# A change to a kernel

A Trainium2 kernel in raw Bass. Each change is traced through the code before it is run; then its result is given, and at the end why.

## The inputs

From the reference program:

~~~python
kernel_name = 'mk_decoder_postln_d4_seqx_r4_2deed3'
~~~

The reference program's inputs, by name, type and shape:

~~~text
x: float32 [4, 1024, 256]
ctx_1024: float32 [4, 77, 256]
fside_BxS2_0: float32 [4, 77]
L0_attn_W_qkv: float32 [768, 256]
L0_attn_b_qkv: float32 [768]
L0_attn_W_proj: float32 [256, 256]
L0_attn_b_proj: float32 [256]
L0_attn_s_act_qkv: float32 []
L0_attn_zp_act_qkv: float32 []
L0_attn_s_w_qkv: float32 [768]
L0_attn_zp_w_qkv: float32 [768]
L0_attn_s_attn: float32 []
L0_attn_zp_attn: float32 []
L0_attn_s_act_proj: float32 []
L0_attn_zp_act_proj: float32 []
L0_attn_s_w_proj: float32 [256]
L0_attn_zp_w_proj: float32 [256]
L0_xattn_Wq: float32 [256, 256]
L0_xattn_Wk: float32 [256, 256]
L0_xattn_Wv: float32 [256, 256]
L0_xattn_Wo: float32 [256, 256]
L0_ffn_wg: float32 [256, 8]
L0_ffn_w_gate: float32 [8, 256, 1024]
L0_ffn_w_down: float32 [8, 1024, 256]
L1_attn_Wq: float32 [256, 256]
L1_attn_bq: float32 [256]
L1_attn_Wk: float32 [256, 256]
L1_attn_bk: float32 [256]
L1_attn_Wv: float32 [256, 256]
L1_attn_bv: float32 [256]
L1_attn_q_scale: float32 [16]
L1_attn_q_bias: float32 [16]
L1_attn_k_scale: float32 [16]
L1_attn_k_bias: float32 [16]
L1_attn_v_scale: float32 [16]
L1_attn_v_bias: float32 [16]
L1_attn_Wo: float32 [256, 256]
L1_attn_bo: float32 [256]
L1_ffn_wqkv: float32 [2, 256, 1536]
L1_ffn_q_scale: float32 [2, 64]
L1_ffn_k_scale: float32 [2, 64]
L1_ffn_wo: float32 [2, 512, 256]
L1_ffn_ln_g: float32 [2, 256]
L1_ffn_ln_b: float32 [2, 256]
L1_ffn_w1: float32 [2, 256, 1364]
L1_ffn_b1: float32 [2, 1364]
L1_ffn_w2: float32 [2, 682, 256]
L1_ffn_b2: float32 [2, 256]
L2_attn_norm_w: float32 [256]
L2_attn_in_proj_w: float32 [1024, 256]
L2_attn_conv_w: float32 [512, 1, 4]
L2_attn_conv_b: float32 [512]
L2_attn_x_proj_w: float32 [96, 512]
L2_attn_dt_proj_w: float32 [512, 64]
L2_attn_dt_proj_b: float32 [512]
L2_attn_A_log: float32 [512, 16]
L2_attn_D: float32 [512]
L2_attn_out_proj_w: float32 [256, 512]
L2_xattn_W: float32 [256, 512]
L2_xattn_b: float32 [256]
L2_ffn_W_fc: float32 [1024, 256]
L2_ffn_W_proj: float32 [256, 1024]
L3_attn_Wq: float32 [256, 256]
L3_attn_bq: float32 [256]
L3_attn_Wk: float32 [256, 64]
L3_attn_bk: float32 [64]
L3_attn_Wv: float32 [256, 64]
L3_attn_bv: float32 [64]
L3_attn_Wc: float32 [64, 64]
L3_attn_We: float32 [64, 64]
L3_attn_Wo: float32 [256, 256]
L3_attn_bo: float32 [256]
L3_attn_gamma: float32 [256]
L3_attn_beta: float32 [256]
L3_xattn_Wq: float32 [256, 256]
L3_xattn_Wkv: float32 [256, 512]
L3_xattn_Wout: float32 [256, 256]
L3_xattn_bout: float32 [256]
L3_ffn_w_queries: float32 [256, 256]
L3_ffn_keys: float32 [4, 128, 2, 32]
L3_ffn_down_embed: float32 [4096, 256]
L3_ffn_up_embed: float32 [4096, 256]
L3_ffn_w_gate: float32 [512, 256]
L3_ffn_w_up: float32 [512, 256]
L3_ffn_w_down: float32 [256, 512]
~~~

## The kernel

This version passes the check below. Parts that the changes do not touch are left out, as marked.

~~~python
from contextlib import ExitStack, contextmanager
import concourse.bass as bass
from concourse import mybir
F32 = mybir.dt.float32
BF16 = mybir.dt.bfloat16
U32 = mybir.dt.uint32
ALU = mybir.AluOpType
ACT = mybir.ActivationFunctionType
AX = mybir.AxisListType
P = 128
BATCH, SEQ, DIM = 4, 1024, 256
TOKENS = BATCH * SEQ
CTX = 77
# ... lines 14 to 16 left out
HEADS, HEAD = 16, 16
SLOT = 32
PACK = P // SLOT
HGS = HEADS // PACK
PADDED = HEADS * SLOT
TILES = SEQ // P
FAR = -float(2 ** 60)
# ... lines 24 to 36 left out
def step(nc, names):
    with ExitStack() as ctx:
        sems = [ctx.enter_context(nc.semaphore(n)) for n in names.split()]
        with nc.Block() as block:
            yield (block, *sems)
        nums = sorted(s.num for s in sems)
        start = 0
        for n in range(len(nums)):
            if n + 1 == len(nums) or nums[n + 1] != nums[n] + 1:
                nc.sync.sem_clear(range(nums[start], nums[n] + 1))
                start = n + 1
        nc.all_engine_barrier(sem_only=True)
# ... lines 49 to 55 left out
def load(nc, pairs):
    with step(nc, "loaded") as (block, loaded):
        @block.sync
        def _(sp):
            for dst, src in pairs:
                sp.dma_start(dst, src).then_inc(loaded, 16)
            sp.wait_ge(loaded, 16 * len(pairs))
# ... lines 63 to 76 left out
def add_norm(chip, toks, psum, product=None, ready=None, bias=None, affine=None, keeps=1.0, beside=None):
# ... lines 78 to 84 left out
    with step(nc, "y_ready sum_ready mean_ready centred squares_ready var_ready root_ready inverse_ready rstd_ready dve_step beside_step") as (
# ... lines 86 to 119 left out
        def _(act):
            for r in range(rounds):
                for g in range(n):
                    for c in range(FC):
                        act.wait_ge(centred, FC * (r * n + g) + c + 1)
                        nc.scalar.activation(sq[:, g, c, :], z[:, g, c, :], ACT.Square).then_inc(squares_ready, 1)
                for g in range(n):
                    act.wait_ge(var_ready, r * n + g + 1)
                    nc.scalar.activation(root[:, g, :], rstd_ps(g)[:, 0:per], ACT.Sqrt, bias=chip.eps[:, 0:1]).then_inc(root_ready, 1)
# ... lines 129 to 171 left out
PARTS = 3
PAIRS = [(0, 0), (0, 1), (0, 2), (1, 0), (1, 1), (2, 0)]
STACK = len(PAIRS) * HEAD
HALF_HEADS = P // HEAD
HALVES = SEQ // GROUP
PER_HALF = GROUP // P
def stack_parts(nc, sp, scratch, parts, stack, tokens, which, m, written, stacked, at):
# ... lines 179 to 181 left out
    for n, pair in enumerate(PAIRS):
        sp.dma_start(stack[n * HEAD:(n + 1) * HEAD, m * HALF_HEADS:(m + 1) * HALF_HEADS, 0:tokens],
                     scratch[pair[which], m * P:(m + 1) * P, 0:tokens].rearrange("(h r) t -> r h t", r=HEAD)).then_inc(stacked, 16)
def split_attention(chip, mode, params, key_bias=None, norm=None, quant=None):
    nc, io = chip.nc, chip.io
    w, wo, b_qk, v_bias, bo = params
    quantised, normed, causal, cross = (mode == m for m in ("quant", "normed", "causal", "cross"))
    own, context, maxed = not cross, cross or causal, not quantised
    extra = PARTS if cross or quantised else 0
    max_row = STACK + extra
    rows = max_row + (PARTS if maxed else 0)
    scale = quant[:, 3:4] if quantised else HEAD ** -0.5
    sides = 2 if own else 1
    blocks = [(t, m) for m in range(2) for t in range(sides)]
    kinds = (1 if context else 0) + (HALVES if own else 0)
    def items(half):
        out = [(None, 0)] if context else []
        if own:
# ... lines 200 to 203 left out
    last_slot = {(g, half): n for n, (g, half, _, _) in enumerate(slots)}
    diagonal = lambda half, kt: causal and kt is not None and kt >= PER_HALF * half
    def first_pass(g):
        out = []
        for qt in range(TILES):
            if context:
                out.append((qt, None, None))
            if own:
# ... lines 212 to 215 left out
    def prepare(m, nx):
        out = [("stage", m, nx)] + ([("contexts", m, nx)] if context else [])
# ... lines 218 to 220 left out
        out += [("vproj", m, nx, j) for j in range(HALVES)] if own else []
# ... lines 222 to 230 left out
    def main_order(has_next):
        order, due = [], {}
        sums_after, normal_after, at_once = (2, 4, 2 if maxed else 1) if own else (1, 2, len(prepare(0, 0)))
        for n, (g, half, kt, off) in enumerate(slots):
# ... lines 235 to 238 left out
            jobs = first_pass(target) if maxed and (not nx or has_next) else []
            spread = max(1, per_group - 3)
            share = jobs[len(jobs) * s // spread:len(jobs) * (s + 1) // spread] if s < spread else []
            take = lambda: [ahead.pop(0) for _ in range(min(at_once, len(ahead))) if s or cross]
# ... lines 243 to 260 left out
    first_order = prepare(0, 1) + (maxima(0, 1, first_pass(0)) + [("turn", 0, 1)] if maxed else [])
    with ExitStack() as ctx:
        sb = lambda name, shape, dt=F32: ctx.enter_context(sbuf(nc, name, shape, dt))
        q_stack = sb("query_stack", [rows, HEADS, SEQ], BF16)
        ot = sb("heads_out", [P, HGS, SEQ])
        probs = sb("probs", [P, 2, 2, 2, GROUP])
        parts = sb("parts", [P, PARTS, SEQ], BF16)
        raws = HALVES if cross else 1
        raw_out = sb("raw_out", [P, raws, GROUP])
        inverse = sb("inverse", [P, raws, PER_HALF * PACK])
        wide_inverse = sb("wide_inverse", [P, raws, PER_HALF * PACK, SLOT])
        stage = chip.z
        room = chip.sq[:, :, :, :].rearrange("p n c t -> p n (c t)")
        features = sb("features", [P, sides, SEQ])[:, :, :] if normed else room
        squares = wide_root = room
        scratch = [nc.dram_tensor(f"{mode}_parts_{t}", (PARTS, DIM, SEQ), BF16).ap() for t in range(2)]
        if own:
            k_stack = sb("key_stack", [rows, HEADS, SEQ], BF16)
            v = sb("head_values", [P, TILES, HEADS, SLOT])
        if maxed:
            row_max = sb("row_max", [P, PACK, TILES, kinds])
            top = sb("top", [P, PACK, TILES])
            top_parts = sb("top_parts", [P, PARTS, PACK, TILES], BF16)
            top_rows = sb("top_rows", [PARTS * PACK * TILES, P], BF16)
            top_dram = nc.dram_tensor(f"{mode}_top", (PARTS, PACK, SEQ), BF16).ap()
        if context:
            keys_c = sb("context_keys", [rows, HEADS, BATCH * CTX], BF16) if cross else None
            context_parts = nc.dram_tensor(f"{mode}_context_parts", (PARTS, DIM, BATCH * CTX), BF16).ap()
            keys_now = sb("context_keys_now", [rows, HEADS, CTX], BF16)
            values_c = sb("context_values", [CTX, BATCH, HEADS, HEAD])
            values_now = sb("context_values_now", [CTX, HEADS, SLOT])
# ... lines 292 to 308 stand in the diff
                    then(nc.vector.tensor_copy(zero, quant[:, 2:3]))
                    then(nc.vector.memset(row, 0.0))
                    for p in range(PARTS):
                        then(nc.vector.tensor_copy(zero_bf, zero))
                        then(nc.vector.tensor_tensor(zero, zero, zero_bf, ALU.subtract))
                        then(nc.vector.scalar_tensor_tensor(out=row, in0=zero_bf, scalar=chip.c(C_PARTROW + p, 1), in1=row,
                                                            op0=ALU.mult, op1=ALU.add))
                    then(nc.vector.tensor_scalar(k_stack[STACK:rows, :, :], k_stack[STACK:rows, :, :], row[STACK:rows, :], None, ALU.mult))
        if context:
            context_stacks(chip, mode, params, key_bias, ot, parts, context_parts, keys_c, values_c)
        def attend(order, b, b_next, s_ps, r_ps, o_ps):
            place = {}
            for step_ in order:
                place[step_] = sum(1 for other in place if other[0] == step_[0])
            ring = {step_: r for r, step_ in enumerate(s for s in order if s[0] in ring_kinds)}
            turns = place
            prepared = [(s[1], s[2]) for s in order if s[0] == "project" and s[3:] == (0, 0)]
            batch_of = lambda nx: b_next if nx else b
            quick = b is None or cross
            raw_index = lambda step_: HALVES * step_[1] + step_[2]
            heads_of = lambda m: slice(m * HALF_HEADS, (m + 1) * HALF_HEADS)
            old_slots = HGS // 2 * per_group
            with step(nc, "staged now_ready keys_loaded squares_ready v_squares v_summed roots_ready inverse_ready root_wide affine_ready v_scaled v_done "
                          "parts_ready written stacked_0 stacked_1 ring_ready ring_read top_ready top_written top_loaded scores_ready scores_raw "
                          "scores_read probs_ready outputs_added raw_ready wide_ready dve_step pool_step") as (
# ... lines 334 to 358 left out
                def _(pe):
# ... lines 360 to 364 left out
                    def stacks_ready(g, nx):
                        m = g * PACK // HALF_HEADS
                        if (m, nx) in prepared:
                            pe.wait_ge(stacked[m], 16 * len(PAIRS) * sides)
                            if context:
                                k = prepared.index((m, nx)) + 1
                                pe.wait_ge(now_ready, (2 if cross else 1) * k)
                                if not cross:
                                    pe.wait_ge(keys_loaded, 16 * len(PAIRS) * k)
                    for step_ in order:
# ... lines 375 to 405 left out
                        elif kind == "max":
# ... lines 407 to 411 left out
                            for i_ in heads:
                                h = PACK * g + i_
                                lhs = q_stack[0:max_row, h, qt * P:(qt + 1) * P]
                                if i is None:
                                    last = nc.tensor.matmul(out[:, i_ * CTX:(i_ + 1) * CTX], lhs, keys_now[0:max_row, h, :], start=True, stop=True)
                                else:
                                    cols = min(GROUP, (qt + 1) * P - j * GROUP) if causal else GROUP
                                    edge = causal and j == qt // PER_HALF
                                    last = nc.tensor.matmul(out[:, 0:cols], lhs, k_stack[0:max_row, h, j * GROUP:j * GROUP + cols],
# ... lines 421 to 429 left out
                        elif kind == "scores":
# ... lines 431 to 439 left out
                            for i in range(2):
                                h = PACK * g + 2 * pair + i
                                k_rows = CTX if kt is None else P
                                keys = keys_now[0:rows, h, :] if kt is None else k_stack[0:rows, h, kt * P:(kt + 1) * P]
                                out = s_ps[0:k_rows, 2 * (e % 2) + i, :]
                                edge = diagonal(half, kt)
                                last = nc.tensor.matmul(out[:, off:GROUP], keys, q_stack[0:rows, h, half * GROUP + off:(half + 1) * GROUP],
# ... lines 447 to 450 left out
                        elif kind == "values":
# ... lines 452 to 456 left out
                            if own and n == old_slots:
# ... lines 458 to 462 left out
                            for i in range(PACK):
                                h = PACK * g + i
                                vals = values_now[:, h, :] if kt is None else v[:, kt, h, :]
# ... lines 466 to 548 left out
                def _(dve):
                    then = in_order(dve, dve_step)
                    tt, ts, copy = nc.vector.tensor_tensor, nc.vector.tensor_scalar, nc.vector.tensor_copy
                    for step_ in order:
# ... lines 553 to 603 left out
                        elif kind == "max":
                            _, g, nx, qt, i, j = step_
                            if i is None:
                                nc.vector.reduce_max(row_max[:, :, qt, 0], src[:, 0:PACK * CTX].rearrange("p (i n) -> p i n", i=PACK),
                                                     AX.X).then_inc(ring_read, 1)
                            else:
                                cols = min(GROUP, (qt + 1) * P - j * GROUP) if causal else GROUP
                                at = j + kinds - HALVES
                                nc.vector.reduce_max(row_max[:, i, qt, at:at + 1], src[:, 0:cols], AX.X).then_inc(ring_read, 1)
                        elif kind == "turn":
                            if r:
                                dve.wait_ge(ring_read, r)
                            then(nc.vector.reduce_max(top[:, :, :], row_max[:, :, :, :], AX.X))
# ... lines 617 to 648 left out
                def _(pool):
                    then = in_order(pool, pool_step)
                    tt, copy = nc.gpsimd.tensor_tensor, nc.gpsimd.tensor_copy
                    for step_ in order:
                        kind = step_[0]
                        if kind == "contexts":
# ... lines 655 to 659 left out
                            if cross:
                                copy(keys_now[:, own_heads, :], keys_c[:, own_heads, bass.ds(batch_of(nx) * CTX, CTX)]).then_inc(now_ready, 1)
                            copy(values_now[:, own_heads, 0:HEAD], values_c[:, bass.ds(batch_of(nx), 1), own_heads, :].rearrange("p o h d -> p (o h) d")).then_inc(now_ready, 1)
# ... lines 663 to 672 left out
                def _(sp):
                    for step_ in order:
                        kind = step_[0]
                        if kind == "contexts" and not cross:
# ... lines 677 to 679 left out
                            for n, pair in enumerate(PAIRS):
                                source = context_parts[pair[1], m * P:(m + 1) * P, bass.ds(batch_of(nx) * CTX, CTX)]
                                sp.dma_start(keys_now[n * HEAD:(n + 1) * HEAD, heads_of(m), :], source.rearrange("(h r) t -> r h t", r=HEAD)).then_inc(keys_loaded, 16)
                        elif kind == "split":
# ... lines 684 to 688 left out
                            stack_parts(nc, sp, scratch[t], parts[:, :, :], k_stack if t else q_stack, SEQ, t, m, written, stacked[m], 16 * PARTS * count)
                        elif kind == "turn":
# ... lines 691 to 694 left out
                            sp.dma_start(q_stack[max_row:rows, PACK * g:PACK * (g + 1), :], top_dram).then_inc(top_loaded, 16)
                    for m, nx in prepared:
                        sp.wait_ge(stacked[m], 16 * len(PAIRS) * sides)
                    if context and not cross:
# ... lines 699 to 714 left out
def context_stacks(chip, mode, params, key_bias, f, parts, scratch, keys_c, values_c):
# ... lines 716 to 718 left out
    with banks(nc, "context_psum", [P, 2 + BATCH, GROUP], F32) as ps, step(
# ... lines 720 to 723 left out
        def _(pe):
            for m in range(FC):
                for c in range(FC):
                    last = nc.tensor.matmul(ps[:, m, 0:width], w[:, 1, c, m * P:(m + 1) * P], chip.ctx_t[:, c, :], start=(c == 0), stop=(c == FC - 1))
                last.then_inc(projected, 1)
            for b in range(BATCH):
                for c in range(FC):
                    last = nc.tensor.matmul(ps[0:CTX, 2 + b, 0:DIM], chip.ctx_t[:, c, b * CTX:(b + 1) * CTX], w[:, 2, c, :], start=(c == 0), stop=(c == FC - 1))
                last.then_inc(projected, 1)
        @block.scalar
        def _(act):
            for m in range(FC):
                act.wait_ge(projected, m + 1)
                nc.scalar.activation(f[:, m, 0:width], ps[:, m, 0:width], ACT.Copy).then_inc(features_ready, 1)
            for b in range(BATCH):
                act.wait_ge(projected, FC + b + 1)
                nc.scalar.activation(values_c[:, b, :, :], ps[0:CTX, 2 + b, 0:DIM].rearrange("p (h d) -> p h d", d=HEAD), ACT.Copy).then_inc(values_ready, 1)
            act.wait_ge(values_ready, BATCH)
        @block.vector
        def _(dve):
# ... lines 744 to 749 left out
            for n, (src, dst, ready) in enumerate(jobs):
# ... lines 751 to 760 left out
        def _(sp):
            if key_bias is not None:
# ... lines 763 to 766 left out
                for h in range(HEADS):
                    sp.dma_start(keys_c[STACK:STACK + PARTS, h, :], at).then_inc(stacked, 16)
            for m in range(FC):
                sp.wait_ge(parts_ready, m + 1)
                own_parts = parts[:, :, m * width:(m + 1) * width]
                if keys_c is not None:
                    stack_parts(nc, sp, scratch, own_parts, keys_c, width, 1, m, written, stacked, 16 * PARTS * m)
# ... lines 774 to 777 left out
            if keys_c is not None:
# ... lines 779 to 792 left out
def quantised_attention(chip):
    nc, io = chip.nc, chip.io
    with ExitStack() as ctx:
        sb = lambda name, shape: ctx.enter_context(sbuf(nc, name, shape, F32))
        params = load_split(chip, ctx, "L0_attn")
        w, wo, b_qk, _, _ = params
# ... lines 799 to 801 left out
        with ExitStack() as early:
# ... lines 803 to 811 left out
            with step(nc, "dve_step") as (block, dve_step):
# ... lines 813 to 842 left out
def cross_attention(chip):
    nc, io = chip.nc, chip.io
    with ExitStack() as ctx:
# ... lines 846 to 848 left out
        split_attention(chip, "cross", params, key_bias=key_bias[:, :])
def normed_attention(chip):
    nc, io = chip.nc, chip.io
    with ExitStack() as ctx:
        sb = lambda name, shape: ctx.enter_context(sbuf(nc, name, shape, F32))
        params = load_split(chip, ctx, "L1_attn")
        w, _, b_qk, v_bias, _ = params
# ... lines 856 to 859 left out
        with banks(nc, "bias_means", [P, 2 * FC], F32) as mean_ps, step(nc, "means_ready dve_step") as (block, means_ready, dve_step):
            @block.tensor
            def _(pe):
                nc.tensor.matmul(mean_ps[:, :], chip.c(C_HEADMEAN), b_qk[:, :, :].rearrange("p t m -> p (t m)"),
                                 start=True, stop=True).then_inc(means_ready, 1)
# ... lines 865 to 886 left out
def linear_attention(chip):
    nc, io = chip.nc, chip.io
    with ExitStack() as ctx:
# ... lines 890 to 902 left out
        with step(nc, "set_") as (block, set_):
            @block.vector
            def _(dve):
                nc.vector.tensor_scalar(bq[:, 1, :], bq[:, 0, :], 1.0, None, ALU.add).then_inc(set_, 1)
                nc.vector.memset(k_rows[:, :, :, :], 0.0).then_inc(set_, 1)
                nc.vector.memset(v_rows[:, :, :, HEAD + 1:], 0.0).then_inc(set_, 1)
                nc.vector.memset(v_rows[:, :, :, HEAD:HEAD + 1], 1.0).then_inc(set_, 1)
                dve.wait_ge(set_, 4)
# ... lines 911 to 916 left out
def linear_features(chip, b, wq, bq, wkv, bkv, wc, wk, wkv_up, q_f, k_f, k_rows, v_rows):
# ... lines 918 to 922 left out
    rows = [(2 + j, k_rows[:, PER_HALF * j:PER_HALF * (j + 1), :, 0:HEAD], 0.0, 1.0) for j in range(HALVES)]
    jobs = queries[:4] + keys + rows + queries[4:]
    with ExitStack() as ctx:
# ... lines 926 to 929 left out
        def source(n):
            bank = ps[:, jobs[n][0], :]
            if jobs[n] in rows:
                return bank.rearrange("p (t s h d) -> p t s h d", t=PER_HALF, s=2, h=KV_HEADS)[:, :, 0, :, :]
            return bank
        def lower(n):
            buf = low[:, n % 3, :]
            if jobs[n] in rows:
                return buf[:, 0:GROUP // 2].rearrange("p (t h d) -> p t h d", t=PER_HALF, h=KV_HEADS)
            return buf
        with step(nc, "down_ready kv_ready latents_ready latents_copied projected rows_copied low_ready exps_ready features_ready") as (
# ... lines 941 to 969 left out
            def _(act):
# ... lines 971 to 979 left out
                for j in range(HALVES):
                    act.wait_ge(features_ready, jobs.index(rows[j]) + 1)
# ... lines 982 to 998 left out
def linear_chunks(chip, q_f, k_f, k_rows, v_rows, ot):
    nc = chip.nc
    with ExitStack() as ctx:
# ... lines 1002 to 1011 left out
        own = lambda g: slice(SLOT * g, SLOT * g + HEAD)
        with step(nc, "products_ready masked_ready state_summed state_ready out_ready raw_ready sums_ready inverse_ready wide_ready spread_ready out_done dve_step") as (
# ... lines 1014 to 1016 left out
            def _(pe):
                def products(c):
                    for g in range(KV_HEADS):
# ... lines 1020 to 1022 left out
                        nc.tensor.matmul(product_ps[:, n % 3, :].rearrange("p (r t) -> p r t", r=REPEAT), k_f[own(g), chunk(c)], q_f[own(g), :, chunk(c)],
# ... lines 1024 to 1113 left out
def context_mlp(chip):
    nc, io = chip.nc, chip.io
    with ExitStack() as ctx:
        rows = ctx.enter_context(sbuf(nc, "context_rows", [CTX, BATCH, DIM], F32))
# ... lines 1118 to 1120 left out
        load(nc, [(rows[:, :, :], io["ctx"].rearrange("(b s) d -> s b d", b=BATCH))])
        halves = SEQ // GROUP
        with nc.Fori(0, BATCH) as b:
            tok = lambda j: bass.ds(b * SEQ + j * GROUP, GROUP)
            with banks(nc, "hidden_psum", [P, 2, GROUP], F32) as ps, step(nc, "staged products_ready hidden_ready") as (
                    block, staged, products_ready, hidden_ready):
                @block.vector
                def _(dve):
                    nc.vector.tensor_copy(stage[:, :, :], chip.ctx_t[:, :, bass.ds(b * CTX, CTX)]).then_inc(staged, 1)
                    nc.vector.tensor_copy(stage_rows[:, 0, :], rows[:, bass.ds(b, 1), :].rearrange("p o d -> p (o d)")).then_inc(staged, 1)
                    dve.wait_ge(staged, 2)
                @block.tensor
                def _(pe):
                    pe.wait_ge(staged, 2)
                    for j in range(halves):
                        for c in range(FC):
                            last = nc.tensor.matmul(ps[0:CTX, j, :], stage[:, c, :], chip.xt[:, c, tok(j)], start=(c == 0), stop=(c == FC - 1))
                        last.then_inc(products_ready, 1)
                @block.scalar
                def _(act):
                    for j in range(halves):
                        act.wait_ge(products_ready, j + 1)
                        nc.scalar.activation(h[:, j, :], ps[0:CTX, j, :], ACT.Gelu_apprx_tanh).then_inc(hidden_ready, 1)
            with banks(nc, "norm_psum", [P, 8, GROUP], F32) as norm_ps:
                add_norm(chip, [tok(j) for j in range(halves)], norm_ps, product=(stage_rows, lambda j, k: h[:, j, :]))
def concat_context(chip):
    nc, io = chip.nc, chip.io
    with ExitStack() as ctx:
# ... lines 1149 to 1155 left out
        with banks(nc, "shift_psum", [P, FC, BATCH], F32) as ps, step(nc, "sums_ready shift_ready dve_step") as (block, sums_ready, shift_ready, dve_step):
            @block.vector
            def _(dve):
                nc.vector.reduce_sum(sums[:, :, :], chip.ctx_t[:, :, :].rearrange("p c (b s) -> p c b s", b=BATCH), AX.X).then_inc(sums_ready, 1)
                dve.wait_ge(shift_ready, FC)
                then = in_order(dve, dve_step)
                for c in range(FC):
                    then(nc.vector.tensor_scalar(shift[:, :, c], ps[:, c, :], 1.0 / CTX, bias[:, c:c + 1], ALU.mult, ALU.add))
            @block.tensor
            def _(pe):
                pe.wait_ge(sums_ready, 1)
                for c in range(FC):
                    for k in range(FC):
                        last = nc.tensor.matmul(ps[:, c, :], w[:, FC + k, c * P:(c + 1) * P], sums[:, k, :], start=(k == 0), stop=(k == FC - 1))
                    last.then_inc(shift_ready, 1)
        with nc.Fori(0, BATCH) as b:
            with step(nc, "staged") as (block, staged):
                @block.vector
                def _(dve):
                    nc.vector.tensor_copy(shift_b[:, :], shift[:, bass.ds(b, 1), :].rearrange("p o c -> p (o c)")).then_inc(staged, 1)
                    dve.wait_ge(staged, 1)
# ... lines 1177 to 1179 left out
def spiking_ffn(chip):
# ... lines 1181 to 1184 left out
    with ExitStack() as ctx:
# ... lines 1186 to 1193 left out
        def group(now, following):
            with step(nc, "h_ready relu_ready squared y_ready y_taken dve_step") as (block, h_ready, relu_ready, squared, y_ready, y_taken, dve_step):
# ... lines 1196 to 1213 left out
                    def _(act):
                        for n in range(ic):
                            act.wait_ge(h_ready, n + 1)
                            nc.scalar.activation(h[:, n, :], h_ps[:, n % 2, :], ACT.Relu).then_inc(relu_ready, 1)
                            act.wait_ge(relu_ready, n + 1)
                            nc.scalar.activation(h[:, n, :], h[:, n, :], ACT.Square).then_inc(squared, 1)
# ... lines 1220 to 1242 left out
TOKEN_TILES = TOKENS // P
ROUND_EXPERTS = 4
def token_rows(chip, rows, logits=None, gate_w=None):
    nc = chip.nc
    per = GROUP // P
    with ExitStack() as ctx:
# ... lines 1249 to 1251 left out
        with nc.Fori(0, GROUPS) as g, step(nc, "staged turned logits_ready copied") as (block, staged, turned, logits_ready, copied):
            @block.vector
            def _(dve):
                nc.vector.tensor_copy(stage[:, :, :], chip.xt[:, :, group_slice(g)]).then_inc(staged, 1)
                if logits is not None:
                    dve.wait_ge(logits_ready, 1)
                    nc.vector.tensor_copy(logits[:, bass.ds(g * per, per), :], logit_ps[:, :, :]).then_inc(copied, 1)
# ... lines 1259 to 1272 left out
            def _(act):
                act.wait_ge(turned, 1)
                nc.scalar.activation(rows[:, bass.ds(g * per, per), :], turn_ps[:, :, :], ACT.Copy).then_inc(copied, 1)
def route(chip, logits, place, scatter_to, gates):
    nc = chip.nc
    E, N = EXPERTS, TOKEN_TILES
    with ExitStack() as ctx:
# ... lines 1280 to 1293 left out
        with step(nc, "hot_ready counts_ready shifted exps_ready dve_step") as (block, hot_ready, counts_ready, shifted, exps_ready, dve_step):
            @block.vector
            def _(dve):
                then = in_order(dve, dve_step)
                tt, ts = nc.vector.tensor_tensor, nc.vector.tensor_scalar
                for k in range(2):
# ... lines 1300 to 1307 left out
                    if k == 0:
                        then(ts(rest[:, :, :], hot[:, 0, :, :], FAR, None, ALU.mult))
# ... lines 1310 to 1348 left out
            def _(act):
                act.wait_ge(shifted, 2)
                nc.scalar.activation(ex[:, :, :], work[:, :, :], ACT.Exp).then_inc(exps_ready, 1)
                nc.scalar.activation(small[:, 2, :], small[:, 1, :], ACT.Exp).then_inc(exps_ready, 1)
            @block.tensor
            def _(pe):
                for k in range(2):
                    pe.wait_ge(hot_ready, k + 1)
                    nc.tensor.matmul(ps[:, 0, k, :, :], chip.c(C_BEFORE), hot[:, k, :, :], start=True, stop=True)
                    last = nc.tensor.matmul(ps[:, 1, k, :, :], chip.c(C_ONES), hot[:, k, :, :], start=True, stop=True)
                last.then_inc(counts_ready, 1)
def expert_ffn(chip):
# ... lines 1361 to 1365 left out
    with ExitStack() as ctx:
# ... lines 1367 to 1369 left out
        with ExitStack() as early:
            rows = early.enter_context(sbuf(nc, "rows", [P, TOKEN_TILES, DIM], F32))
# ... lines 1372 to 1377 left out
            with step(nc, "cleared") as (block, cleared):
                @block.gpsimd
                def _(pool):
                    nc.gpsimd.memset(zeros[:, :], 0.0).then_inc(cleared, 1)
                @block.sync
                def _(sp):
                    sp.wait_ge(cleared, 1)
                    for n in range(whole.shape[0]):
                        sp.dma_start(whole[n], zeros[:, :]).then_inc(zeroed, 16)
            token_rows(chip, rows, logits, gate_w)
            route(chip, logits, place, scatter_to, gates)
            scattered = chip.keep_semaphore("scattered")
            with nc.Block() as block:
                @block.gpsimd
                def _(pool):
                    pool.wait_ge(zeroed, 16 * whole.shape[0])
                    for t in range(TOKEN_TILES):
                        for k in range(2):
                            nc.gpsimd.indirect_dma_start(
                                out=dispatched, out_offset=bass.IndirectOffsetOnAxis(ap=scatter_to[:, k, t:t + 1], axis=0),
                                in_=rows[:, t, :], in_offset=None, bounds_check=slots - 1, oob_is_err=False).then_inc(scattered, 16)
                    pool.wait_ge(scattered, 16 * 2 * TOKEN_TILES)
        with ExitStack() as mid:
# ... lines 1401 to 1410 left out
            with nc.Fori(0, EXPERTS // ROUND_EXPERTS) as round_, step(
# ... lines 1412 to 1468 left out
                def _(act):
                    for m in range(ROUND_EXPERTS * parts * ic):
                        if m >= ic and m % ic == 0:
                            act.wait_ge(y_ready, m // ic * per)
                        act.wait_ge(h_ready, m + 1)
                        nc.scalar.activation(h[:, m % ic, :], h_ps[:, m % 4, :], ACT.Gelu).then_inc(hidden_ready, 1)
# ... lines 1475 to 1490 left out
def combine(chip, ctx, produced, place, gates):
# ... lines 1492 to 1496 left out
    at = sb("place_now", [P, tiles, 2], U32)
# ... lines 1498 to 1503 left out
            def _(pool):
                nc.gpsimd.tensor_copy(at[:, :, :].rearrange("p t k -> p k t"), place[:, :, bass.ds(g * tiles, tiles)]).then_inc(staged, 1)
                pool.wait_ge(staged, 1)
                for t in range(tiles):
                    for k in range(2):
                        nc.gpsimd.indirect_dma_start(out=got[:, t, k, :], out_offset=None, in_=produced,
                                                     in_offset=bass.IndirectOffsetOnAxis(ap=at[:, t, k:k + 1], axis=0)).then_inc(gathered[t], 16)
        return program
    def mix(g, more):
        with step(nc, "mixed_ready turned dve_step") as (block, mixed_ready, turned, dve_step):
            @block.vector
            def _(dve):
                then = in_order(dve, dve_step)
                then(nc.vector.tensor_copy(gate[:, :, :], gates[:, :, bass.ds(g * tiles, tiles)]))
                for t in range(tiles):
                    dve.wait_ge(gathered[t], 32 * g + 32)
                    then(nc.vector.tensor_scalar(mixed[:, t, :], got[:, t, 0, :], gate[:, 0, t:t + 1], None, ALU.mult))
                    nc.vector.scalar_tensor_tensor(out=mixed[:, t, :], in0=got[:, t, 1, :], scalar=gate[:, 1, t:t + 1], in1=mixed[:, t, :],
                                                   op0=ALU.mult, op1=ALU.add).then_inc(mixed_ready, 1)
            @block.tensor
            def _(pe):
                per = tiles // 2
                for t in range(tiles):
                    pe.wait_ge(mixed_ready, t + 1)
                    for c in range(FC):
                        last = nc.tensor.transpose(ps[:, 4 * (t // per) + c, (t % per) * P:(t % per + 1) * P], mixed[:, t, c * P:(c + 1) * P], chip.c(C_ID))
                last.then_inc(turned, 1)
        add_norm(chip, [bass.ds((g * 2 + i) * GROUP, GROUP) for i in range(2)], ps, ready=lambda i, c: ps[:, 4 * i + c, :], beside=gather(g + 1) if more else None)
    with step(nc, "staged") as (block, staged):
# ... lines 1533 to 1536 left out
WIDE_HEADS, WIDE = 8, 64
# ... lines 1538 to 1541 left out
def local_transformer(chip):
    nc, io = chip.nc, chip.io
    with ExitStack() as ctx:
        sb = lambda name, shape: ctx.enter_context(sbuf(nc, name, shape, F32))
        inner = sb("inner", [P, FC, TOKENS])
        with step(nc, "copied") as (block, copied):
            @block.scalar
            def _(act):
                nc.scalar.activation(inner[:, :, :], chip.xt[:, :, :], ACT.Copy).then_inc(copied, 1)
                act.wait_ge(copied, 1)
# ... lines 1552 to 1582 left out
def window_attention(chip, layer, inner):
# ... lines 1584 to 1586 left out
    with ExitStack() as ctx:
# ... lines 1588 to 1611 left out
        with step(nc, "set_") as (block, set_):
            @block.vector
            def _(dve):
                for i in range(2):
                    nc.vector.tensor_copy(masks[:, i, 0, :], chip.c(C_FARN)).then_inc(set_, 1)
                    nc.vector.tensor_copy(masks[:, i, 1, :], chip.c(C_FART)).then_inc(set_, 1)
                wide = lambda t, d0: scales[:, t, d0:d0 + half].rearrange("p (o d) -> p o d", o=1).to_broadcast((P, TILES, half))
                for t in range(2):
                    for a in range(2):
                        for d0 in (0, half):
                            nc.vector.tensor_tensor(tables[:, a, :, t, d0:d0 + half], tables[:, a, :, t, d0:d0 + half], wide(t, d0 if a == 0 else half - d0),
                                                    ALU.mult).then_inc(set_, 1)
                dve.wait_ge(set_, 12)
# ... lines 1625 to 1627 left out
        both = lambda bank: bank.rearrange("p (h n) -> p h n", h=2)
        turned_bank = lambda bank, i: bank.rearrange("p (h s n) -> p h s n", h=2, s=2)[:, :, 0:windows(i), :]
        with step(nc, "shift_ready products_ready squares_ready sums_ready root_ready values_ready normed sin_ready qk_ready turned q_copied k_copied "
# ... lines 1631 to 1636 left out
            def _(pe):
# ... lines 1638 to 1656 left out
                def score(i, part):
# ... lines 1658 to 1665 left out
                    for m in range(2):
                        for which in range(windows(i)):
                            for n in range(2):
                                h = heads(part)[2 * n + m]
                                rows = slice(WIDE * (h % 2), WIDE * (h % 2) + WIDE)
                                last = nc.tensor.matmul(both(score_ps[:, n, :])[:, m, which * P:(which + 1) * P], qk_t[rows, i.c % 4, 0, h // 2, :],
                                                        qk_t[rows, (i.c - which) % 4, 1, h // 2, :], start=False, stop=(m == 1 and which == windows(i) - 1))
# ... lines 1673 to 1800 left out
            def _(dve):
# ... lines 1802 to 1812 left out
                def maxima(i, part):
# ... lines 1814 to 1816 left out
                    own = top[:, i.c % 2, HP * part:HP * (part + 1)]
                    nc.vector.reduce_max(own, score_ps[:, :, :].rearrange("p b (h n) -> p (b h) n", h=2)[:, :, 0:span(i)], AX.X).then_inc(max_ready, 1)
                    dve.wait_ge(max_ready, i.count(2, part + 1))
                    ts(own, own, -WIDE ** 0.5, None, ALU.mult).then_inc(top_ready, 1)
                def normalise(i):
                    own = root[:, i.c % 2, :]
                    dve.wait_ge(root_ready, i.count(1, 1))
                    ts(own, own, 1e-12, None, ALU.max).then_inc(clipped, 1)
                    dve.wait_ge(clipped, i.count(1, 1))
                    nc.vector.reciprocal(own, own).then_inc(inverse_ready, 1)
# ... lines 1827 to 1829 left out
                    tt(qk[:, i.c % 2, :, :], product_ps[:, 0:2, :].rearrange("p b (h d) -> p (b h) d", d=WIDE),
                       own.rearrange("p (h o) -> p h o", o=1).to_broadcast((P, H2, WIDE)), ALU.mult).then_inc(normed, 1)
                def cosines(i):
                    dve.wait_ge(normed, i.count(1, 1))
                    for t in range(2):
                        own = slice(t * WIDE_HEADS, (t + 1) * WIDE_HEADS)
                        table = tables[:, 0, i.c % TILES, t, :].rearrange("p (o d) -> p o d", o=1).to_broadcast((P, WIDE_HEADS, WIDE))
                        tt(qk_cos[:, i.c % 2, own, :], qk[:, i.c % 2, own, :], table, ALU.mult).then_inc(cos_ready, 1)
# ... lines 1838 to 1847 left out
                def scale_out(i):
                    own = den[:, i.c % 2, :]
                    dve.wait_ge(out_ready, i.count(1, 1))
                    nc.vector.reciprocal(own, own).then_inc(den_ready, 1)
# ... lines 1852 to 1897 left out
            def _(pool):
                def iteration(tile):
                    i = tile(0)
                    if i:
                        pool.wait_ge(normed, i.count(1, 1))
                        for t in range(2):
                            own = slice(t * WIDE_HEADS, (t + 1) * WIDE_HEADS)
                            for d0 in (0, half):
                                table = tables[:, 1, i.c % TILES, t, d0:d0 + half].rearrange("p (o d) -> p o d", o=1).to_broadcast((P, WIDE_HEADS, half))
                                nc.gpsimd.tensor_tensor(qk_sin[:, i.c % 2, own, d0:d0 + half], qk[:, i.c % 2, own, half - d0:WIDE - d0], table, ALU.mult).then_inc(sin_ready, 1)
                through_tiles(pool, late, iteration)
def gated_ffn(chip, layer, inner):
    nc, io = chip.nc, chip.io
    with ExitStack() as ctx:
# ... lines 1912 to 1921 left out
        after = sb("gated_after", [P, FC, TOKENS])
# ... lines 1923 to 1925 left out
        with nc.Fori(0, BATCH) as b, step(
# ... lines 1927 to 1932 left out
            def _(pe):
# ... lines 1934 to 1949 left out
                for k, (j, n) in enumerate(pairs):
# ... lines 1951 to 1967 left out
            def _(act):
# ... lines 1969 to 1975 left out
                for k, (j, n) in enumerate(pairs):
# ... lines 1977 to 1981 left out
            def _(dve):
# ... lines 1983 to 2002 left out
                for k, (j, n) in enumerate(pairs):
# ... lines 2004 to 2011 left out
        with step(nc, "copied") as (block, copied):
            @block.scalar
            def _(act):
                nc.scalar.activation(inner[:, 0, :], after[:, 0, :], ACT.Copy).then_inc(copied, 1)
            @block.vector
            def _(dve):
                nc.vector.tensor_copy(inner[:, 1, :], after[:, 1, :]).then_inc(copied, 1)
STATES, TAPS, RANK = 16, 4, 64
SC = 2 * DIM // P
def state_space(chip):
# ... lines 2022 to 2024 left out
    with ExitStack() as ctx:
# ... lines 2026 to 2046 left out
        with step(nc, "exp_ready dve_step") as (block, exp_ready, dve_step):
            @block.scalar
            def _(act):
                nc.scalar.activation(a_log[:, :, :], a_log[:, :, :], ACT.Exp).then_inc(exp_ready, 1)
            @block.vector
            def _(dve):
                dve.wait_ge(exp_ready, 1)
                then = in_order(dve, dve_step)
                then(nc.vector.tensor_scalar(a_log[:, :, :], a_log[:, :, :], -1.0, None, ALU.mult))
                then(nc.vector.memset(xs[:, :, 0:TAPS - 1], 0.0))
                then(nc.vector.tensor_copy(pick[:, :], whole_pick))
                for part in range(PARTS):
                    then(nc.vector.tensor_copy(w_states[:, :, part * 2 * STATES:(part + 1) * 2 * STATES], w_x[:, :, RANK:RANK + 2 * STATES]))
# ... lines 2060 to 2066 left out
def ssm_inputs(chip, b, w_in, norm_w, xs, gate):
    nc = chip.nc
    halves = SEQ // GROUP
    with ExitStack() as ctx:
# ... lines 2071 to 2074 left out
        with step(nc, "squares_ready mean_ready rms_ready h_ready in_ready in_copied dve_step") as (
# ... lines 2076 to 2079 left out
            def _(act):
# ... lines 2081 to 2089 left out
                for n, (m, j) in enumerate(jobs):
# ... lines 2091 to 2098 left out
            def _(pe):
# ... lines 2100 to 2105 left out
                for n, (m, j) in enumerate(jobs):
# ... lines 2107 to 2113 left out
            def _(dve):
                then = in_order(dve, dve_step)
                for j in range(halves):
                    dve.wait_ge(rms_ready, j + 1)
                    then(nc.vector.reciprocal(rms[:, :], rms[:, :]))
                    for c in range(FC):
                        last = nc.vector.scalar_tensor_tensor(out=h[:, c, j * GROUP:(j + 1) * GROUP], in0=x(c, j), scalar=norm_w[:, c:c + 1],
                                                              in1=rms[:, :], op0=ALU.mult, op1=ALU.mult)
                    last.then_inc(h_ready, 1)
def ssm_steps(chip, conv, per_feature, w_x, w_states, w_dt, xs, states, u, dt, du):
    nc = chip.nc
    halves, rows = SEQ // GROUP, PARTS * 2 * STATES
    with ExitStack() as ctx:
# ... lines 2127 to 2130 left out
        low, rest = sb("ssm_low", [RANK, SEQ]), series[0:rows, :]
# ... lines 2132 to 2134 left out
        with step(nc, "conv_ready u_ready low_ready low_copied rest_ready dt_ready shifted_ready size_ready exp_ready log_ready dt_done dve_step") as (
# ... lines 2136 to 2183 left out
            def _(pool):
                for c in range(SC):
                    pool.wait_ge(dt_done, c + 1)
                    nc.gpsimd.tensor_tensor(du[:, c, :], dt[:, c, :], u[:, c, :], ALU.mult)
            @block.scalar
            def _(act):
# ... lines 2190 to 2194 left out
                nc.scalar.activation(rest, flat(st_ps[:, :, :])[0:rows, :], ACT.Copy).then_inc(rest_ready, 1)
# ... lines 2196 to 2206 left out
            def _(pe):
                for c in range(SC):
                    pe.wait_ge(u_ready, c + 1)
                    for j in range(halves):
                        own = u[:, c, j * GROUP:(j + 1) * GROUP]
                        nc.tensor.matmul(low_ps[0:RANK, j, :], w_x[:, c, 0:RANK], own, start=(c == 0), stop=(c == SC - 1))
                        last = nc.tensor.matmul(st_ps[0:rows, j, :], w_states[:, c, :], own, start=(c == 0), stop=(c == SC - 1))
# ... lines 2214 to 2265 left out
            def _(act):
                for i in range(total):
                    c, n = divmod(i, STATES)
                    act.wait_ge(in_spread, i + 1)
                    if i >= 2:
                        act.wait_ge(added_ready, i - 1)
                    nc.scalar.activation(state_in[:, i % 2, :], b_ps[:, i % 2, :], ACT.Copy).then_inc(in_copied, 1)
                    if i >= 2:
                        act.wait_ge(state_ready, i - 1)
                    nc.scalar.activation(decay[:, i % 2, :], dt[:, c, :], ACT.Exp, scale=a[:, c, n:n + 1]).then_inc(decay_ready, 1)
            @block.gpsimd
            def _(pool):
                for i in range(total):
                    pool.wait_ge(in_copied, i + 1)
                    if i >= 2:
                        pool.wait_ge(state_ready, i - 1)
                    nc.gpsimd.tensor_tensor(added[:, i % 2, :], du[:, i // STATES, :], state_in[:, i % 2, :], ALU.mult).then_inc(added_ready, 1)
# ... lines 2283 to 2304 left out
KEYS, TOP, SIDES, RHEADS, RDIM = 128, 8, 2, 4, 32
# ... lines 2306 to 2318 left out
        for when in ("now", "next"):
# ... lines 2320 to 2338 left out
            def _(pool):
                nc.gpsimd.tensor_copy(b["pick_now"][:, :, :], b["pick_next"][:, :, :]).then_inc(taken, 1)
                pool.wait_ge(taken, 1)
                for n in range(FETCHED):
                    fetch_row(nc, b, arrived, 0, n)
# ... lines 2344 to 2359 left out
def retrieval_step(chip, b, arrived, y_ps, now, following):
    nc, io = chip.nc, chip.io
    per, rc = PER_HALF, RINNER // P
    current, ahead = now is not None, following is not None
# ... lines 2364 to 2375 left out
    with ExitStack() as ctx:
# ... lines 2377 to 2379 left out
        with step(nc, "taken pair_ready gate_ready hidden_ready staged q_ready q_copied turned rows_ready sims_ready sims_copied sims_used "
# ... lines 2381 to 2385 left out
                def _(pool):
                    for t in range(per):
                        for n in range(FETCHED if t == 0 else 0, PICKS):
                            if t and n % TOP == 0:
                                pool.wait_ge(summed, RHEADS * (t - 1) + n // TOP + 1)
                            fetch_row(nc, b, arrived, t, n)
# ... lines 2392 to 2440 left out
            def _(act):
# ... lines 2442 to 2453 left out
                for kind, t, h in order:
# ... lines 2455 to 2471 left out
                    elif kind == "dots":
                        act.wait_ge(dot_ready, PICKS * t + TOP * (h + 1))
                        own = slice(TOP * h, TOP * (h + 1))
                        nc.scalar.activation(b["act"][:, t, own], b["dots"][:, t, own], ACT.Silu).then_inc(dots_active, 1)
# ... lines 2476 to 2484 left out
            def _(dve):
# ... lines 2486 to 2490 left out
                def best_keys(t, s):
                    dve.wait_ge(sims_copied, t + 1)
                    for h in range(RHEADS):
                        own = b["sims"][:, s, h * KEYS:(h + 1) * KEYS]
# ... lines 2495 to 2538 left out
                for kind, t, h in order:
# ... lines 2540 to 2562 left out
                    elif kind == "mix":
                        own = slice(TOP * h, TOP * (h + 1))
                        dve.wait_ge(dots_active, RHEADS * t + h + 1)
                        tt(b["act"][:, t, own], b["act"][:, t, own], b["weight_now"][:, t, h, :], ALU.mult).then_inc(weighted, 1)
# ... lines 2567 to 2632 left out
            def _(dve):
                for dst, src in ((chip.id_bf, C_ID), (chip.far_t, C_FART), (chip.far_n, C_FARN)):
                    nc.vector.tensor_copy(dst[:, :], chip.c(src)).then_inc(copied, 1)
                dve.wait_ge(copied, 3)
# ... lines 2637 to 2640 left out
            def _(sp):
                sp.dma_start(out.rearrange("(c p) t -> p c t", p=P), chip.xt[:, :, :]).then_inc(stored, 16)
                sp.wait_ge(stored, 16)
# ... lines 2644 to 2715 left out
    both = np.zeros((P, P), f)
# ... lines 2717 to 2739 left out
~~~

## The check

Each version is built for the chip and then run in the instruction-level simulator with its race detector on. The run must end, and the outputs must be finite and agree with the reference within bounds. A version can fail by a data race, a semaphore race, a deadlock, NaN or inf, wrong values, a read of memory that it has not written, or a refusal by the build. The simulator fills memory that was never written with NaN and refuses most reads of bytes that still belong to an earlier tile.

## Change 1, to the kernel above

~~~diff
--- before.py
+++ after.py
@@ -292,17 +292,25 @@
         if normed:
             head_root = sb("head_root", [P, sides, TILES, HALF_HEADS])
             value_root = sb("value_root", [P, TILES, HALF_HEADS])
-        with step(nc, "set dve_step") as (block, set_, dve_step):
+        with step(nc, "set set_by_pool dve_step") as (block, set_, set_by_pool, dve_step):
+            fills = [(q_stack[STACK:rows, :, :], 1.0)] if extra else []
+            fills += [(k_stack[STACK:rows, :, :], 1.0), (v[:, :, :, HEAD + 1:], 0.0), (v[:, :, :, HEAD:HEAD + 1], 1.0)] if own else []
+            fills += [((keys_c if cross else keys_now)[STACK:rows, :, :], 1.0), (values_now[:, :, HEAD + 1:], 0.0),
+                      (values_now[:, :, HEAD:HEAD + 1], 1.0)] if context else []
+            fills += [(row_max[:, :, :, :], FAR)] if maxed else []
+            @block.gpsimd
+            def _(pool):
+                for n, (buffer, value) in enumerate(fills[0::2]):
+                    if n:
+                        pool.wait_ge(set_by_pool, n)
+                    nc.gpsimd.memset(buffer, value).then_inc(set_by_pool, 1)
             @block.vector
             def _(dve):
-                fills = [(q_stack[STACK:rows, :, :], 1.0)] if extra else []
-                fills += [(k_stack[STACK:rows, :, :], 1.0), (v[:, :, :, HEAD + 1:], 0.0), (v[:, :, :, HEAD:HEAD + 1], 1.0)] if own else []
-                fills += [((keys_c if cross else keys_now)[STACK:rows, :, :], 1.0), (values_now[:, :, HEAD + 1:], 0.0),
-                          (values_now[:, :, HEAD:HEAD + 1], 1.0)] if context else []
-                fills += [(row_max[:, :, :, :], FAR)] if maxed else []
-                for buffer, value in fills:
+                for buffer, value in fills[1::2]:
                     nc.vector.memset(buffer, value).then_inc(set_, 1)
-                dve.wait_ge(set_, len(fills))
+                if fills[1::2]:
+                    dve.wait_ge(set_, len(fills[1::2]))
+                dve.wait_ge(set_by_pool, len(fills[0::2]))
                 if quantised:
                     then = in_order(dve, dve_step)
                     zero, zero_bf, row = inverse[:, 0, 0:1], parts[:, 0, 0:1], inverse[:, 0, 1:2]
~~~

### Trace

1. The diff has one hunk, in the set-up step of `split_attention`.
   - The `step` call gains the semaphore `set_by_pool`.
   - The list `fills` moves out of the vector function into the enclosing block.
   - A new gpsimd function memsets `fills[0::2]`, incrementing `set_by_pool`.
   - The vector function memsets `fills[1::2]`, incrementing `set_`, then waits on both semaphores.
   - Buffers touched are `q_stack`, `k_stack`, `v`, `keys_c`/`keys_now`, `values_now` and `row_max`. No PSUM and no DMA is involved.

2. Names and unpacking. The string "set set_by_pool dve_step" gives three semaphores, and `step` yields `(block, *sems)`, unpacked as `(block, set_, set_by_pool, dve_step)`: four values into one plus three, in the same order. `fills` is complete before either function is defined, so both closures see the full list. Each conditional arm names only tensors of its own mode: `k_stack` and `v` exist under `if own`, `row_max` under `if maxed`, `keys_now` and `values_now` under `if context`, and `keys_c` is a tensor under `cross`. The arms are conditional expressions, so an unchosen arm is never evaluated.

3. Mode "quant": own, no context, not maxed, extra = 3, so `rows` = 96 + 3 = 99. The list is q_stack[96:99], k_stack[96:99], v pad (columns 17 to 31), v one (column 16), four entries. Pool takes entries 0 and 2 (q_stack, v pad). Vector takes 1 and 3 (k_stack, v one).
   - Pool: n = 0 does no wait, memset, count 1. n = 1 waits for 1, memset, count 2.
   - Vector: two memsets bring `set_` to 2; it waits for 2, then waits for `set_by_pool` >= 2.
   
   All four fills have landed when the quantised part starts.

4. Mode "normed": own, maxed, extra = 0, `rows` = 99. The list is k_stack[96:99], v pad, v one, row_max. Pool takes k_stack and v one; Vector takes v pad and row_max. Waits are 2 and 2.

5. Mode "causal": own, context, maxed, `rows` = 99. The seven entries are k_stack, v pad, v one, keys_now, values_now pad, values_now one, row_max. Pool takes indices 0, 2, 4, 6: k_stack, v one, values_now pad, row_max. Its waits are 1, 2, 3 before the second, third and fourth memset, and the count ends at 4. Vector takes 1, 3, 5: v pad, keys_now, values_now one, with `set_` ending at 3. The final waits are 3 and 4, equal to `len(fills[1::2])` and `len(fills[0::2])`.

6. Mode "cross": not own, context, maxed, extra = 3, `rows` = 102. The five entries are q_stack[96:102], keys_c[96:102], values_now pad, values_now one, row_max. Pool takes 0, 2, 4 (three increments); Vector takes 1 and 3 (two increments). Final waits are 2 and 3. Nothing is dropped from the list by the split, since even and odd strides cover every index once.

7. Do Pool and Vector write the same bytes at the same time? The close pair is v: one engine writes `v[:, :, :, HEAD + 1:]`, the other `v[:, :, :, HEAD:HEAD + 1]`. In a slot of 32 fp32 values, byte ranges are 68 to 127 and 64 to 67, repeated each 128 bytes. The address spans interleave, but no byte is shared. The same offsets hold for `values_now`. q_stack, k_stack, keys and row_max are separate tensors, each written by a single engine. The slices close this as disjoint; no claim of order is needed.

8. Does the quantised tail meet a Pool write? It writes `inverse[:, 0, 0:1]`, `parts[:, 0, 0:1]`, `inverse[:, 0, 1:2]`, none of which is in `fills`. It then reads and writes `k_stack[STACK:rows, :, :]`. In this mode k_stack is index 1, a Vector memset, waited for by `dve.wait_ge(set_, len(fills[1::2]))`. That wait covers the read-after-write, which the Trainium skill's page "VectorE: DVE Perf Modes" says a DRAIN does not make safe. It is there.

9. Pool's own order. Its memsets touch different bytes and none reads, so the stale-read warning between Q7 cores has no reader here. The waits on `set_by_pool` further serialise them. Could a wait be met by different increments? Only Pool increments it, one per memset, each waited before the next is issued; the value n means exactly the first n memsets. `set_` is incremented by Vector alone and waited only at its total.

10. Deadlock: Pool waits only for its own completed memsets, Vector for its own and Pool's. No engine waits for Vector inside this step. `fills[0::2]` is at least two long in each mode, so the Pool total is always reached, and `if fills[1::2]` is true each time.

11. Is the last Pool increment ordered with the clear? Vector waits for Pool's full total before leaving the block, and Sync's `sem_clear` follows the block's end, then `all_engine_barrier`. The clear already depended on the block joining Vector to Sync for `set_`; the new semaphore arrives on the same path through Vector. `nums` is sorted and covers all three numbers, so `set_by_pool` is cleared too.

12. Legality on the new engine. All Pool targets are SBUF, so the ban on PSUM does not apply. The start partitions are 0 or 96, with 3 or 6 rows at 96, ending by 102. The widest patterns are partition plus three free dims (v: 128, 8, 16, 15 or 1). Dtypes are bf16 and fp32 with constants 1.0, 0.0 and FAR = -2^60, all representable; row_max is fp32. The Trainium skill lists `memset` among the common GPSIMD operations in "GPSIMD Engine Reference". A gpsimd memset with a barrier-ending step already stands in `expert_ffn`. Shared port contention with Vector costs time only.

13. Readers after the step. `context_stacks` writes `keys_c[STACK:STACK + PARTS]` by DMA and `values_c`; Pool writes `values_now[:, own_heads, 0:HEAD]`; Vector reads `row_max`; TensorE reads `q_stack[0:rows]`, `k_stack`, `v`, `values_now`. All of these are in later steps, behind the barrier after Vector's two waits. Pool's memsets start only once the preceding `step` has passed its barrier, so earlier tenants of the bytes are treated as before. The code loading `params` is left out and is not altered.

14. Space: one more semaphore in a step of three, while the attention step opens about thirty. No SBUF is added.

15. Weighing: no fault was found on any of the four modes. The riskiest new access is the concurrent pair on `v` columns 16 and 17 to 31 from two engines. The disjoint slices close it, and `dve.wait_ge(set_by_pool, len(fills[0::2]))` closes everything downstream. The forecast is a pass, with values unchanged.

Verdict before the run: it passes the check (chance of passing: 95 in 100).

### Result

The version passed the check.

## Why change 1 passed

A near version failed with a data race:

~~~text
RaceCondition: Serialization hazard (Pool instruction with Q7 core 0 writing SBUF partitions 96-111 then Pool instruction with Q7 core 6 writing SBUF partitions 96-111): the earlier instruction is Pool instruction #5 and engine Pool is only synchronized with Pool instructions through #4 when the current instruction issues; two Q7 cores both reading, or both writing, the same 16 SBUF partitions at the same time can corrupt data and hang the Pool engine (seen on trn2 hardware). Make the Pool engine wait for the earlier instruction's completion before it issues the current one.
Earlier instruction:
[cut]
~~~

From that version to this one:

~~~diff
--- before.py
+++ after.py
@@ -293,5 +293,5 @@
             head_root = sb("head_root", [P, sides, TILES, HALF_HEADS])
             value_root = sb("value_root", [P, TILES, HALF_HEADS])
-        with step(nc, "set dve_step") as (block, set_, dve_step):
+        with step(nc, "set set_by_pool dve_step") as (block, set_, set_by_pool, dve_step):
             fills = [(q_stack[STACK:rows, :, :], 1.0)] if extra else []
             fills += [(k_stack[STACK:rows, :, :], 1.0), (v[:, :, :, HEAD + 1:], 0.0), (v[:, :, :, HEAD:HEAD + 1], 1.0)] if own else []
@@ -301,11 +301,15 @@
             @block.gpsimd
             def _(pool):
-                for buffer, value in fills[0::2]:
-                    nc.gpsimd.memset(buffer, value).then_inc(set_, 1)
+                for n, (buffer, value) in enumerate(fills[0::2]):
+                    if n:
+                        pool.wait_ge(set_by_pool, n)
+                    nc.gpsimd.memset(buffer, value).then_inc(set_by_pool, 1)
             @block.vector
             def _(dve):
                 for buffer, value in fills[1::2]:
                     nc.vector.memset(buffer, value).then_inc(set_, 1)
-                dve.wait_ge(set_, len(fills))
+                if fills[1::2]:
+                    dve.wait_ge(set_, len(fills[1::2]))
+                dve.wait_ge(set_by_pool, len(fills[0::2]))
                 if quantised:
                     then = in_order(dve, dve_step)
~~~

The riskiest place is Pool's own sequence of memsets, because their start partitions differ. In the quantised mode `fills[0::2]` is `q_stack[STACK:rows, :, :]`, rows 96 to 98, followed by the `v` pad on partitions 0 to 127. Q7 cores are counted from the operand's start partition, so core 0 serves 96-111 in the first memset and core 6 serves 96-111 in the second. In the normed and causal modes `k_stack[STACK:rows]` followed by `v` column 16 has the same shape.

The near version issued these memsets back to back with no wait. Its message reports exactly that: core 0 and then core 6, both writing 96-111, with Pool synchronised only through #4 when #5 is the earlier instruction. The message does not name the tensors; the quantised pair, `q_stack` followed by the `v` pad, fits, and `q_stack` followed by `row_max` in the cross mode has the same shape. The rule that two cores must not both write the same 16 partitions at once comes from the message, and different bytes do not excuse it. The GPSIMD page supplies the basis: consecutive Pool instructions are no barrier between cores.

Here `pool.wait_ge(set_by_pool, n)` holds each memset until the first n have completed. The separate semaphore matters: `set_` is also raised by Vector, so a count of n on it would not mean n Pool memsets.

On a chip. No chip run of this version is shown, and a pass in the simulator leaves that open.

The trace in hindsight. The forecast was right, but the trace reached it without naming the main risk. Step 9 quotes the protecting waits and shows that n means the first n Pool memsets, which is what decides the case. It treats them as surplus, though, because the memsets "touch different bytes and none reads", and never considers two cores writing the same 16 partitions. Step 12 had the start partitions, 0 or 96, and did not use them. Step 15 ranks the Pool and Vector pair on `v` as riskiest; the near run failed on Pool against Pool. The recounts hold: fill totals 4, 4, 7 and 5, Pool shares 2, 2, 4 and 3. Step 11 rests on how the block joins its engines, which is not printed; the pass settles that for the simulator only.

To carry over. When several memsets move to Pool, compare the start partitions of each with those of every earlier one that Pool has not waited for: if different Q7 cores would write the same 16 partitions, check for an explicit drain of Pool between the two, or for a wait on the earlier memset's completion, on a semaphore that only Pool raises, or whose uncounted increments are each ordered after the wait or after the increments it counted, even where the bytes are disjoint.
